# Layout of the embed and layer-top products of the first GNN layer in PSUM: banks, matmul split and the two evacuations

A Trainium2 kernel in raw Bass, reviewed for correctness before it was run.

## The reference

~~~python
import numpy as np
import jax
import jax.numpy as jnp
def _softmax(x, axis=-1):
    return jax.nn.softmax(x, axis=axis)
def _gelu(x):
    return jax.nn.gelu(x, approximate=True)
def _silu(x):
    return jax.nn.silu(x)
def _sigmoid(x):
    return jax.nn.sigmoid(x)
def _layernorm(x, axis=-1, eps=1e-05):
    m = jnp.mean(x, axis=axis, keepdims=True)
    v = jnp.var(x, axis=axis, keepdims=True)
    return (x - m) / jnp.sqrt(v + eps)
def _scatter_add(tgt, idx, src, axis=0):
    return tgt.at[idx].add(src)
def _segment_sum(src, seg, n):
    return jax.ops.segment_sum(src, seg, n)
kernel_name = 'mk_adj_preln_d2_adj_r2_1636cf'
def setup_inputs(seed: int=0):
    np.random.seed(seed)
    _w = jnp.asarray
    def _rec_inputs():
        import jax
        import jax.numpy as jnp
        _gk = jax.random.key(seed)
        x = -4.645e-05 + 0.05002 * jax.random.normal(jax.random.fold_in(_gk, 1), (4096, 128), jnp.float32)
        _a = jax.random.bernoulli(jax.random.fold_in(_gk, 2), 0.000976562, (4096, 4096))
        _a = jnp.logical_or(_a, jnp.swapaxes(_a, -1, -2))
        _a = jnp.logical_or(_a, jnp.eye(4096, dtype=bool))
        _af = _a.astype(jnp.float32)
        _af = _af / jnp.maximum(_af.sum(-1, keepdims=True), 1.0)
        adj = _af
        return (x, adj)
    x, adj = _rec_inputs()
    def _L0_gnn_setup():
        import jax, jax.numpy as jnp
        import numpy as np
        EPS = 1e-07
        MAX_TANH = 1.0 - 1e-06
        def _norm(v):
            return jnp.maximum(jnp.linalg.norm(v, axis=-1, keepdims=True), EPS)
        def log_map_zero(y):
            n = _norm(y)
            return jnp.arctanh(jnp.clip(n, 0.0, MAX_TANH)) * y / n
        def exp_map_zero(v):
            n = _norm(v)
            return jnp.tanh(n) * v / n
        def h_add(x, y):
            xy = jnp.sum(x * y, axis=-1, keepdims=True)
            x2 = jnp.sum(x * x, axis=-1, keepdims=True)
            y2 = jnp.sum(y * y, axis=-1, keepdims=True)
            num = (1.0 + 2.0 * xy + y2) * x + (1.0 - x2) * y
            den = 1.0 + 2.0 * xy + x2 * y2
            return num / jnp.maximum(den, EPS)
        def h_mul(x, W):
            return exp_map_zero(log_map_zero(x) @ W)
        key = jax.random.key(seed)
        k1, k2, k3, k4 = jax.random.split(key, 4)
        N, F_IN, F_OUT = (4096, 128, 128)
        x = 0.05 * jax.random.normal(k1, (N, F_IN), dtype=jnp.float32)
        a = (jax.random.uniform(k2, (N, N)) < 0.01).astype(jnp.float32)
        adj = a / jnp.maximum(a.sum(axis=1, keepdims=True), 1.0)
        lim_e = np.sqrt(6.0 / (F_IN + F_IN)) * np.sqrt(2.0)
        lim_l = np.sqrt(6.0 / (2 * F_IN + F_OUT)) * np.sqrt(2.0)
        embed = jax.random.uniform(k3, (F_IN, F_IN), minval=-lim_e, maxval=lim_e, dtype=jnp.float32)
        layer = jax.random.uniform(k4, (2 * F_IN, F_OUT), minval=-lim_l, maxval=lim_l, dtype=jnp.float32)
        embed_bias = jnp.zeros((F_IN,), dtype=jnp.float32)
        layer_bias = jnp.zeros((F_OUT,), dtype=jnp.float32)
        return {'x': x, 'adj': adj, 'embed': embed, 'layer': layer, 'embed_bias': embed_bias, 'layer_bias': layer_bias}
    _L0_gnn_all = _L0_gnn_setup()
    _L0_gnn_in = {k: v for k, v in _L0_gnn_all.items() if k in ('embed', 'layer', 'embed_bias', 'layer_bias')}
    del _L0_gnn_all
    def _L1_gnn_setup():
        import jax, jax.numpy as jnp
        import numpy as np
        N = 4096
        F_IN = 128
        F_OUT = 128
        BLOCK = 64
        def _graph_pool(out, adj):
            neg = jnp.asarray(jnp.finfo(out.dtype).min, out.dtype)
            def body(_, adj_blk):
                masked = jnp.where(adj_blk[:, :, None] != 0, out[None, :, :], neg)
                return (None, jnp.max(masked, axis=1))
            _, blocks = jax.lax.scan(body, None, adj.reshape(N // BLOCK, BLOCK, N))
            return blocks.reshape(N, out.shape[-1])
        key = jax.random.key(seed)
        k_in, k_adj, k_w, k_b = jax.random.split(key, 4)
        x = jax.random.normal(k_in, (N, F_IN), dtype=jnp.float32)
        adj = (jax.random.uniform(k_adj, (N, N)) < 0.01).astype(jnp.float32)
        adj = adj.at[jnp.arange(N), jnp.arange(N)].set(1.0)
        stdv = 1.0 / np.sqrt(F_OUT)
        weight = jax.random.uniform(k_w, (F_IN, F_OUT), minval=-stdv, maxval=stdv, dtype=jnp.float32)
        bias = jax.random.uniform(k_b, (F_OUT,), minval=-stdv, maxval=stdv, dtype=jnp.float32)
        return {'input': x, 'adj': adj, 'weight': weight, 'bias': bias}
    _L1_gnn_all = _L1_gnn_setup()
    _L1_gnn_in = {k: v for k, v in _L1_gnn_all.items() if k in ('weight', 'bias')}
    del _L1_gnn_all
    return {'x': x, 'adj': adj, 'L0_gnn_embed': _L0_gnn_in['embed'], 'L0_gnn_layer': _L0_gnn_in['layer'], 'L0_gnn_embed_bias': _L0_gnn_in['embed_bias'], 'L0_gnn_layer_bias': _L0_gnn_in['layer_bias'], 'L1_gnn_weight': _L1_gnn_in['weight'], 'L1_gnn_bias': _L1_gnn_in['bias']}
def reference(x, adj, L0_gnn_embed, L0_gnn_layer, L0_gnn_embed_bias, L0_gnn_layer_bias, L1_gnn_weight, L1_gnn_bias):
    import jax
    import jax.numpy as jnp
    def _L0_gnn_ref(x, adj, embed, layer, embed_bias, layer_bias):
        import jax, jax.numpy as jnp
        import numpy as np
        EPS = 1e-07
        MAX_TANH = 1.0 - 1e-06
        def _norm(v):
            return jnp.maximum(jnp.linalg.norm(v, axis=-1, keepdims=True), EPS)
        def log_map_zero(y):
            n = _norm(y)
            return jnp.arctanh(jnp.clip(n, 0.0, MAX_TANH)) * y / n
        def exp_map_zero(v):
            n = _norm(v)
            return jnp.tanh(n) * v / n
        def h_add(x, y):
            xy = jnp.sum(x * y, axis=-1, keepdims=True)
            x2 = jnp.sum(x * x, axis=-1, keepdims=True)
            y2 = jnp.sum(y * y, axis=-1, keepdims=True)
            num = (1.0 + 2.0 * xy + y2) * x + (1.0 - x2) * y
            den = 1.0 + 2.0 * xy + x2 * y2
            return num / jnp.maximum(den, EPS)
        def h_mul(x, W):
            return exp_map_zero(log_map_zero(x) @ W)
        h = h_mul(x, embed)
        h = h_add(h, embed_bias[None, :])
        neigh = exp_map_zero(adj @ log_map_zero(h))
        out = h_mul(jnp.concatenate((x, neigh), axis=1), layer)
        out = h_add(out, layer_bias[None, :])
        return out
    def _L1_gnn_ref(input, adj, weight, bias):
        import jax, jax.numpy as jnp
        import numpy as np
        N = 4096
        F_IN = 128
        F_OUT = 128
        BLOCK = 64
        def _graph_pool(out, adj):
            neg = jnp.asarray(jnp.finfo(out.dtype).min, out.dtype)
            def body(_, adj_blk):
                masked = jnp.where(adj_blk[:, :, None] != 0, out[None, :, :], neg)
                return (None, jnp.max(masked, axis=1))
            _, blocks = jax.lax.scan(body, None, adj.reshape(N // BLOCK, BLOCK, N))
            return blocks.reshape(N, out.shape[-1])
        h = input @ weight
        out = jnp.maximum(adj @ h + bias, 0.0)
        return _graph_pool(out, adj)
    h = jnp.maximum(_layernorm(x, axis=-1), 0.0)
    x = x + _L0_gnn_ref(h, adj, L0_gnn_embed, L0_gnn_layer, L0_gnn_embed_bias, L0_gnn_layer_bias)
    h = jnp.maximum(_layernorm(x, axis=-1), 0.0)
    x = x + _L1_gnn_ref(h, adj, L1_gnn_weight, L1_gnn_bias)
    return x
_drawn_inputs = setup_inputs
def setup_inputs(seed=0):
    import zlib
    import numpy as np
    out = dict(_drawn_inputs(seed))
    spreads = {'L0_gnn_embed_bias': (0.0, 0.1), 'L0_gnn_layer_bias': (0.0, 0.1)}
    factors = {}
    for name, (base, spread) in spreads.items():
        noise = np.random.default_rng([zlib.crc32(name.encode()), seed]).standard_normal(out[name].shape)
        drawn = base * np.exp(spread * noise) if base else spread * noise
        out[name] = jnp.asarray(drawn.astype(out[name].dtype))
    for name, factor in factors.items():
        out[name] = (out[name] * factor).astype(out[name].dtype)
    return out
~~~

## The kernel before

This version failed with a data race:

~~~text
PsumBankConflict: PSUM bank conflict (core 0): Activation READ(ps) and the earlier DVE READ(ps) both use PSUM bank 2, partitions 0-31, and nothing orders them: the earlier instruction is DVE instruction #25 and engine Activation is only synchronized with DVE instructions through #22. Two engines may not access one 2048-byte PSUM bank within the same 32-partition quadrant at the same time, reads included and whether or not their bytes overlap (here partitions 0-127 on DVE and 0-127 on Activation): the bank is one single-ported RAM per partition and the hardware does not arbitrate. On trn2 the NEFF runs to completion and NRT reports TRAINIUM_NC_ERROR_TYPE_PSUM_COLLISION (NRT_EXEC_COMPLETED_WITH_ERR, code 1004), a colliding read can return corrupted data and a colliding Activation or DVE write is mostly dropped; measured for every pairing of a PE write, an Activation read or write and a DVE read or write in one block, clean across quadrants and across banks. Order the two with a semaphore wait, or put them on different banks. (neuron-cc's scheduler fences such pairs, in a pass concourse does not run; Tile serializes the accesses to each PSUM bank.)
Prior Instruction I-1990 : DVE TensorCopy wait:S[mmg_ok]>=1 out=[dt.float32@Q_set:[[4096, 128], [1, 512]]] in=[dt.float32@ps_set+1152:[[4096, 128], [256, 4], [1, 128]]]  update:S[q_ok]++1
[cut]
~~~

Parts that the change does not touch are left out, as marked.

~~~python
from contextlib import ExitStack
import concourse.bass as bass
from concourse import mybir
F32 = mybir.dt.float32
BF16 = mybir.dt.bfloat16
U32 = mybir.dt.uint32
I32 = mybir.dt.int32
ALU = mybir.AluOpType
ACT = mybir.ActivationFunctionType
AX_X = mybir.AxisListType.X
P = 128
N = 4096
F = 128
T = N // P
GT = 4
G = T // GT
GC = GT * F
CW = 512
NB = N // CW
CJ = 8
NC = T // CJ
CH = 2
NK = T // CH
TOP = 8
SLOTS = 32
CAND = NK * TOP
DEG = SLOTS + 1
PAIR = 2
RINGP = 4
JF = 1088
MAX_ITER = SLOTS * (T // PAIR) // RINGP
FLT_MAX = 3.4028234663852886e38
EPS = 1e-7
EPS2 = EPS * EPS
MAX_TANH = 1.0 - 1e-6
LN_EPS = 1e-5
SERIES_BELOW = 0.25
TANH_SERIES = [-1382.0 / 155925, 62.0 / 2835, -17.0 / 315, 2.0 / 15, -1.0 / 3, 1.0]
ATANH_SERIES = [1.0 / 13, 1.0 / 11, 1.0 / 9, 1.0 / 7, 1.0 / 5, 1.0 / 3, 1.0]
def build_gnn(nc, x, adj, adj_blocks, embed, layer, embed_bias, layer_bias, weight, bias, out):
    with ExitStack() as ctx:
        def sb(name, shape, dt=F32):
            return ctx.enter_context(nc.sbuf_tensor(name, shape, dt))
        def sem(name):
            return ctx.enter_context(nc.semaphore(name))
        pool_table = nc.dram_tensor("pool_table", [N + 1, F], F32, kind="Internal").ap()
        x_mid = nc.dram_tensor("x_mid", [N, F], F32, kind="Internal").ap()
        sorted_lists = nc.dram_tensor("sorted_lists", [N, SLOTS + 1], U32, kind="Internal").ap()
        X = sb("X", [P, T * F])
        S = sb("S", [P, T * F])
        GH = sb("GH", [P, T * F])
        Q = sb("Q", [P, T * F])
        TT = sb("TT", [P, T * F])
        V = sb("V", [P, T * F])
        ring = sb("ring", [P, NC, CJ, CW])
        cand_blk = sb("cand_blk", [P, GT, NK, TOP])
        cand = sb("cand", [P, T, CAND])
        rT = sb("rT", [P, 2, GC])
        out_t = rT[:, 0, :]
        rows_out = rT[:, 1, :].rearrange("p (t f) -> p t f", t=GT)
        w_cat = sb("w_cat", [P, 2 * F])
        w_bot = sb("w_bot", [P, F])
        w_l1 = sb("w_l1", [P, F])
# ... lines 64 to 102 left out
        R = {n: sb("r_" + n, [P, T]) for n in names}
        b2e = sb("b2e", [P, 1])
        b2l = sb("b2l", [P, 1])
        ps = ctx.enter_context(nc.psum_tensor("ps", [P, 8, 512], F32))
# ... lines 107 to 122 left out
        mmg_ok = sem("mmg_ok")
        g_ok = sem("g_ok")
        q_ok = sem("q_ok")
        gb_ok = sem("gb_ok")
        sq3_ok = sem("sq3_ok")
# ... lines 128 to 193 left out
        y4_out = sem("y4_out")
        def grp(a, g):
            return a[:, g * GC:(g + 1) * GC]
        def grp3(a, g):
            return grp(a, g).rearrange("p (t f) -> p t f", t=GT)
        def bank3(b):
            return ps[:, b, :].rearrange("p (t f) -> p t f", t=GT)
        def per_row(r, g):
            return R[r][:, g * GT:(g + 1) * GT].unsqueeze(2).to_broadcast([P, GT, F])
# ... lines 203 to 212 left out
        def _(sp):
            for i in range(4):
                n = T // 4
                sp.dma_start(X[:, i * n * F:(i + 1) * n * F].rearrange("p (t f) -> p t f", f=F),
                             x_rows[:, i * n:(i + 1) * n, :]).then_inc(x_in[i], 16)
            for dst, src in ((w_cat[:, 0:F], embed), (w_cat[:, F:2 * F], layer[0:F, :]), (w_bot[:, :], layer[F:2 * F, :]),
                             (w_l1[:, :], weight),
                             (eb[:, :], embed_bias.rearrange("(a f) -> a f", a=1).to_broadcast([P, F])),
# ... lines 221 to 275 left out
        def _(pool):
# ... lines 277 to 294 left out
            for g in range(G):
                pool.wait_ge(nm_ok, g + 1)
                g_.tensor_tensor(grp3(S, g), grp3(X, g), per_row("nm", g), ALU.add).then_inc(cen_ok, 1)
            for g in range(G):
                pool.wait_ge(g_ok, g + 1)
                pool.wait_ge(vs_ok, g + 1)
                g_.tensor_tensor(grp3(TT, g), grp3(GH, g), per_feature(eb), ALU.mult).then_inc(gb_ok, 1)
            pool.wait_ge(ab_ok, 1)
            for g in range(G):
                g_.tensor_tensor(grp3(S, g), per_feature(eb), per_row("be", g), ALU.mult).then_inc(bb_ok, 1)
            pool.wait_ge(a12_ok, 1)
            for g in range(G):
                g_.tensor_tensor(grp3(S, g), grp3(Q, g), per_row("a1", g), ALU.mult).then_inc(qa_ok, 1)
            for g in range(G):
                pool.wait_ge(z_ok, g + 1)
                g_.tensor_tensor(grp3(V, g), grp3(TT, g), per_feature(lb), ALU.mult).then_inc(zlb_ok, 1)
            pool.wait_ge(ab2_ok, 1)
            for g in range(G):
                g_.tensor_tensor(grp3(V, g), per_feature(lb), per_row("be", g), ALU.mult).then_inc(lbb_ok, 1)
            for g in range(G):
                pool.wait_ge(nm2_ok, g + 1)
                g_.tensor_tensor(grp3(S, g), grp3(X, g), per_row("nm", g), ALU.add).then_inc(cen2_ok, 1)
            pool.wait_ge(h_ready, G)
            g_.iota(deg_i, pattern=[[1, DEG], [0, T]], base=0, channel_multiplier=0).then_inc(deg_ok, 1)
            with pool.Fori(0, NB) as ib:
                pool.wait_ge(outt_ok, ib + 1)
                g_.tensor_copy(V[:, bass.ds(ib * CW, CW)], out_t).then_inc(outt_kept, 1)
            pool.wait_ge(rank_ok, 1)
            for t in range(T):
                g_.indirect_dma_start(out=sorted_lists, out_offset=bass.IndirectOffsetOnAxis(ap=rank_u[:, t:t + 1], axis=0),
                                      in_=lists[:, t, :], in_offset=None).then_inc(scattered, 16)
            pool.wait_ge(slists_in, 16)
            pool.wait_ge(x2_out, 16)
            for t in range(T):
                g_.indirect_dma_start(out=Q[:, t * F:(t + 1) * F], out_offset=None, in_=x_mid,
                                      in_offset=bass.IndirectOffsetOnAxis(ap=slists[:, t, SLOTS:SLOTS + 1], axis=0))\
                    .then_inc(xs_in, 16)
            pool.wait_ge(flag_ready, 1)
            pool.wait_ge(jobs_ready, 1)
            pool.wait_ge(table_done, 1)
            flagged = pool.value_load(flag_i[0:1, 0:1], min_val=0, max_val=1)
            n_iter = pool.value_load(jobs_n[0:1, 0:1], min_val=1, max_val=MAX_ITER)
            with pool.If(flagged < 1):
                with pool.Fori(0, n_iter) as it:
                    for s in range(RINGP):
                        pool.wait_ge(stage_ok[s], it + 1)
                        for a in range(PAIR):
                            c = s * PAIR + a
                            g_.indirect_dma_start(out=got[:, (s * PAIR + a) * F:(s * PAIR + a + 1) * F], out_offset=None, in_=pool_table,
                                                  in_offset=bass.IndirectOffsetOnAxis(ap=stage[:, c:c + 1], axis=0))\
                                .then_inc(got_in[c], 16)
                for t in range(T):
                    pool.wait_ge(y_ok, t // GT + 1)
                    g_.indirect_dma_start(out=out, out_offset=bass.IndirectOffsetOnAxis(ap=slists[:, t, SLOTS:SLOTS + 1], axis=0),
                                          in_=S[:, t * F:(t + 1) * F], in_offset=None).then_inc(y_out, 16)
                pool.wait_ge(y_out, 16 * T)
            with pool.Else():
                pool.nop()
            pool.nop()
        @block.scalar
        def _(act):
            a_ = nc.scalar
            n_asked = [0]
            n_answered = [0]
            def ask():
                n_asked[0] += 1
                act.wait_ge(asked, n_asked[0])
            def answer(ins):
                n_answered[0] += 1
                ins.then_inc(answered, 1)
            def root():
                ask()
                answer(a_.activation(R["mid"][:, :], R["ask"][:, :], ACT.Ln))
                act.wait_ge(answered, n_answered[0])
                answer(a_.activation(R["ans"][:, :], R["mid"][:, :], ACT.Exp, scale=0.5))
            def exp_m2():
                ask()
                answer(a_.activation(R["ans"][:, :], R["ask"][:, :], ACT.Exp, scale=-2.0))
            def two_logs():
                ask()
                answer(a_.activation(R["mid"][:, :], R["ask"][:, :], ACT.Ln, bias=1.0))
                answer(a_.activation(R["ans"][:, :], R["ask"][:, :], ACT.Ln, bias=1.0, scale=-1.0))
            for g in range(G):
                act.wait_ge(cen_ok, g + 1)
                a_.activation(grp(TT, g), grp(S, g), ACT.Square).then_inc(sq1_ok, 1)
                act.wait_ge(relu_ok, g + 1)
                act.wait_ge(sq1_ok, g + 1)
                a_.activation(grp(S, g), grp(V, g), ACT.Square).then_inc(sq2_ok, 1)
                act.wait_ge(trp_ok, g + 1)
                if g >= 2:
                    act.wait_ge(mmg_ok, g - 1)
                a_.activation(rT[:, g % 2, :], ps[:, g % 2, :], ACT.Copy).then_inc(rT_ok, 1)
                act.wait_ge(mmg_ok, g + 1)
                a_.activation(grp3(GH, g), ps[:, 2 + 2 * (g % 2):4 + 2 * (g % 2), :]
                              .rearrange("p b (t w) -> p (b t) w", t=2)[:, :, 0:F], ACT.Copy).then_inc(g_ok, 1)
                act.wait_ge(g_ok, g + 1)
                act.wait_ge(r2_ok, g + 1)
                a_.activation(grp(S, g), grp(GH, g), ACT.Square).then_inc(sq3_ok, 1)
            root()
            root()
            two_logs()
            root()
            exp_m2()
            root()
            two_logs()
            with act.Fori(0, NB) as ib:
                for m in range(NK):
                    if m % (NK // NC) == 0:
                        act.wait_ge(adj_in[m // (NK // NC)], 16 * ib + 16)
                    act.wait_ge(keys_made[m % 2], (NK // 2) * ib + m // 2)
                    j = m % (NK // NC) * CH
                    a_.activation(mask[:, m % 2, :, :], ring[:, m // (NK // NC), j:j + CH, :], ACT.Sign)\
                        .then_inc(mask_ready[m % 2], 1)
                act.wait_ge(acc_made, ib + 1)
                if True:
                    a_.activation(V[:, bass.ds(ib * CW, CW)], ps[:, 0, :], ACT.Copy).then_inc(acc_read, 1)
                    a_.activation(S[:, bass.ds(ib * CW, CW)], ps[:, 0, :], ACT.Square).then_inc(acc_read, 1)
            for g in range(G):
                act.wait_ge(mmq_ok, g + 1)
                a_.activation(grp(GH, g), ps[:, 1 + g % 2, :], ACT.Copy).then_inc(q2_ok, 1)
            root()
            exp_m2()
            root()
            two_logs()
            for g in range(G):
                act.wait_ge(z_ok, g + 1)
                a_.activation(grp(S, g), grp(TT, g), ACT.Square).then_inc(zz_ok, 1)
            root()
            exp_m2()
            for g in range(G):
                act.wait_ge(cen2_ok, g + 1)
                a_.activation(grp(TT, g), grp(S, g), ACT.Square).then_inc(sq4_ok, 1)
                act.wait_ge(trp2_ok, g + 1)
                if g >= 2:
                    act.wait_ge(mmh_ok, g - 1)
                a_.activation(rT[:, g % 2, :], ps[:, 3 + g % 2, :], ACT.Copy).then_inc(rT2_ok, 1)
                act.wait_ge(mmh_ok, g + 1)
                a_.activation(grp(GH, g), ps[:, 5 + g % 2, :], ACT.Copy).then_inc(hraw_ok, 1)
            root()
            def rows_of(ib):
                act.wait_ge(trp3_ok, ib + 1)
                act.wait_ge(rows_out_sem, 16 * ib)
                a_.activation(rows_out, bank3(1), ACT.Copy).then_inc(rows_ok, 1)
            def l1_block(ib, first=False):
                for c in range(NC):
                    act.wait_ge(adj_in[c], 16 * ib + 16 * (NB + 1))
                    act.wait_ge(junk_step, NC * ib + c)
                    a_.activation(S[:, :], ring[:, c, :, :].rearrange("p j w -> p (j w)"), ACT.Relu, scale=-1.0,
                                  accum_out=neg[:, bass.ds(ib * NC + c, 1)]).then_inc(neg_ok, 1)
                    act.wait_ge(neg_ok, NC * ib + c + 1)
                    act.sem_inc(junk_step, 1)
                    if c == 1 and not first:
                        rows_of(ib - 1)
                act.wait_ge(acc1_made, ib + 1)
                act.wait_ge(outt_kept, ib)
                act.wait_ge(trp3_ok, ib)
                a_.activation(out_t, ps[:, 0, :], ACT.Relu, bias=bias_col[:, 0:1]).then_inc(outt_ok, 1)
            l1_block(0, True)
            with act.Fori(1, NB) as ib:
                l1_block(ib)
            rows_of(NB - 1)
        @block.tensor
        def _(pe):
            pe.wait_ge(consts, n_const)
            pe.wait_ge(w_in, 16 * 7)
            for g in range(G):
                pe.wait_ge(relu_ok, g + 1)
                if g >= 2:
                    pe.wait_ge(rT_ok, g - 1)
                for t in range(GT):
                    mm = pe.transpose(ps[:, g % 2, t * F:(t + 1) * F], V[:, (g * GT + t) * F:(g * GT + t + 1) * F], ident[:, :])
                mm.then_inc(trp_ok, 1)
                pe.wait_ge(rT_ok, g + 1)
                if g >= 2:
                    pe.wait_ge(g_ok, g - 1)
                    pe.wait_ge(q_ok, g - 1)
                for t in range(GT):
                    mm = pe.matmul(ps[:, 2 + 2 * (g % 2) + t // 2, (t % 2) * 2 * F:(t % 2 + 1) * 2 * F],
                                   rT[:, g % 2, t * F:(t + 1) * F], w_cat[:, :], start=True, stop=True)
                mm.then_inc(mmg_ok, 1)
            pe.wait_ge(q_ok, G)
            with pe.Fori(0, NB) as ib:
                for m in range(NK):
                    if m % (NK // NC) == 0:
                        pe.wait_ge(adj_in[m // (NK // NC)], 16 * ib + 16)
                    pe.wait_ge(mask_ready[m % 2], (NK // 2) * ib + m // 2 + 1)
                    pe.wait_ge(keys_read[m % 2], (NK // 2) * ib + m // 2)
                    for t in range(GT):
                        for j in range(CH):
                            mm = pe.matmul(ps[:, 4 + 2 * (m % 2) + t // 2,
                                              (t % 2) * CH * P + j * P:(t % 2) * CH * P + (j + 1) * P],
                                           mask[:, m % 2, j, t * P:(t + 1) * P], diag[:, j, :], start=True, stop=True)
                    mm.then_inc(keys_made[m % 2], 1)
                    if m == 0:
                        pe.wait_ge(acc_read, 2 * ib)
                    if m % (GT // CH) == 0:
                        pe.wait_ge(t_ready, m // (GT // CH) + 1)
                    for j in range(CH):
                        jb = m * CH + j
                        mm = pe.matmul(ps[:, 0, :], TT[:, jb * F:(jb + 1) * F],
                                       ring[:, jb // CJ, jb % CJ, :], start=(jb == 0), stop=(jb == T - 1))
                    if m == NK - 1:
                        mm.then_inc(acc_made, 1)
                        pe.wait_ge(acc_made, ib + 1)
                        pe.sem_inc(chunk_used, 1)
                    elif m % (NK // NC) == NK // NC - 1:
                        mm.then_inc(chunk_used, 1)
            pe.wait_ge(acc_read, 2 * NB)
            for t in range(T):
                mm = pe.matmul(ps[:, 0, t:t + 1], S[:, t * P:(t + 1) * P], ones[:, 0:1], start=True, stop=True)
            mm.then_inc(nv2_ok, 1)
            for g in range(G):
                if g >= 2:
                    pe.wait_ge(q2_ok, g - 1)
                for t in range(GT):
                    mm = pe.matmul(ps[:, 1 + g % 2, t * F:(t + 1) * F], V[:, (g * GT + t) * P:(g * GT + t + 1) * P],
                                   w_bot[:, :], start=True, stop=True)
                mm.then_inc(mmq_ok, 1)
            for g in range(G):
                pe.wait_ge(relu2_ok, g + 1)
                if g >= 2:
                    pe.wait_ge(rT2_ok, g - 1)
                for t in range(GT):
                    mm = pe.transpose(ps[:, 3 + g % 2, t * F:(t + 1) * F], V[:, (g * GT + t) * F:(g * GT + t + 1) * F], ident[:, :])
                mm.then_inc(trp2_ok, 1)
                pe.wait_ge(rT2_ok, g + 1)
                if g >= 2:
                    pe.wait_ge(hraw_ok, g - 1)
                for t in range(GT):
                    mm = pe.matmul(ps[:, 5 + g % 2, t * F:(t + 1) * F], rT[:, g % 2, t * F:(t + 1) * F], w_l1[:, :],
                                   start=True, stop=True)
                mm.then_inc(mmh_ok, 1)
            pe.wait_ge(hraw_ok, G)
            def turn_rows(ib):
                pe.wait_ge(outt_ok, ib + 1)
                pe.wait_ge(rows_ok, ib)
                for t in range(GT):
                    mm = pe.transpose(ps[:, 1, t * F:(t + 1) * F], out_t[:, t * P:(t + 1) * P], ident[:, :])
                mm.then_inc(trp3_ok, 1)
            def l1_block(ib, first=False):
                pe.wait_ge(outt_ok, ib)
                for jb in range(T):
                    if jb % CJ == 0:
                        pe.wait_ge(adj_in[jb // CJ], 16 * ib + 16 * (NB + 1))
                    if first and jb % GT == 0:
                        pe.wait_ge(h_ready, jb // GT + 1)
                    mm = pe.matmul(ps[:, 0, :], GH[:, jb * F:(jb + 1) * F], ring[:, jb // CJ, jb % CJ, :],
                                   start=(jb == 0), stop=(jb == T - 1))
                    if jb == T - 1:
                        mm.then_inc(acc1_made, 1)
                        pe.wait_ge(acc1_made, ib + 1)
                        pe.sem_inc(chunk_used, 1)
                    elif jb % CJ == CJ - 1:
                        mm.then_inc(chunk_used, 1)
                    if jb == CJ - 1 and not first:
                        turn_rows(ib - 1)
            l1_block(0, True)
            with pe.Fori(1, 5) as ib:
                l1_block(ib)
            pe.wait_ge(onehot_ok, 1)
            for b, lhs in ((2, below), (5, ones_bf)):
                for k, c in enumerate(range(0, DEG * T, 512)):
                    w = min(512, DEG * T - c)
                    mm = pe.matmul(ps[:, b + k, 0:w], lhs[:, :], onehot[:, c:c + w], start=True, stop=True)
            mm.then_inc(count_ok, 1)
            with pe.Fori(5, NB) as ib:
                l1_block(ib)
            turn_rows(NB - 1)
            pe.wait_ge(flags_ok, 1)
            pe.matmul(ps[:, 0, 0:1], ones[:, :], flags[:, 0:1], start=True, stop=True).then_inc(flagsum_ok, 1)
            pe.wait_ge(flag_ready, 1)
            flagged = pe.value_load(flag_i[0:1, 0:1], min_val=0, max_val=1)
            with pe.If(flagged > 0):
                pe.wait_ge(dense_ok, 1)
                for t in range(T):
                    if t >= 2:
                        pe.wait_ge(y4_ok, t - 1)
                    pe.transpose(ps[:, 2 + t % 2, 0:F], TT[:, t * P:(t + 1) * P], ident[:, :]).then_inc(trp4_ok, 1)
            with pe.Else():
                pe.nop()
            pe.nop()
        @block.vector
        def _(dve):
# ... lines 578 to 583 left out
                ins.then_inc(v_step, 1)
                dve.wait_ge(v_step, n_step[0])
            def ts(o, a, s1, s2=None, op0=ALU.mult, op1=None):
                step(v_.tensor_scalar(o, a, s1, s2, op0, op1) if op1 is not None else v_.tensor_scalar(o, a, s1, s2, op0))
            def tt(o, a, b, op):
                step(v_.tensor_tensor(o, a, b, op))
            def stt(o, a, s, b, op0, op1):
                step(v_.scalar_tensor_tensor(out=o, in0=a, scalar=s, in1=b, op0=op0, op1=op1))
            def r(n):
                return R[n][:, :]
            def ask_scalar(steps):
                n_asked[0] += 1
                dve.sem_inc(asked, 1)
                n_answered[0] += steps
                dve.wait_ge(answered, n_answered[0])
            def root(o, a, least):
                ts(r("ask"), r(a), least, None, ALU.max)
                ask_scalar(2)
                step(v_.reciprocal(r("t0"), r("ans")))
                tt(r("t0"), r("t0"), r("ask"), ALU.mult)
                tt(r("t0"), r("t0"), r("ans"), ALU.add)
                ts(r(o), r("t0"), 0.5)
            def blend(o, n, n_sq, series, exact):
                ts(r("t1"), r(n_sq), SERIES_BELOW ** 2, None, ALU.min)
                ts(r("t2"), r("t1"), series[0])
                for c in series[1:-1]:
                    stt(r("t2"), r("t2"), c, r("t1"), ALU.add, ALU.mult)
                ts(r("t2"), r("t2"), series[-1], None, ALU.add)
                tt(r("t2"), r("t2"), r(exact), ALU.subtract)
                stt(r("t2"), r(n), SERIES_BELOW, r("t2"), ALU.is_lt, ALU.mult)
                tt(r(o), r("t2"), r(exact), ALU.add)
            def tanh_over(o, n, n_sq):
                ts(r("ask"), r(n), 1.0)
                ask_scalar(1)
                ts(r("t0"), r("ans"), 1.0, None, ALU.add)
                tt(r("t0"), r("t0"), r(n), ALU.mult)
                step(v_.reciprocal(r("t0"), r("t0")))
                ts(r("t3"), r("ans"), -1.0, 1.0, ALU.mult, ALU.add)
                tt(r("t3"), r("t3"), r("t0"), ALU.mult)
                blend(o, n, n_sq, TANH_SERIES, "t3")
            def atanh_over(o, n, n_sq):
                ts(r("ask"), r(n), MAX_TANH, None, ALU.min)
                ask_scalar(2)
                tt(r("t3"), r("mid"), r("ans"), ALU.subtract)
                step(v_.reciprocal(r("t0"), r(n)))
                stt(r("t3"), r("t3"), 0.5, r("t0"), ALU.mult, ALU.mult)
                blend(o, n, n_sq, ATANH_SERIES, "t3")
            def mobius(sq, dot, b2):
                tt(r("t1"), r("kap"), r(dot), ALU.mult)
                ts(r("t1"), r("t1"), 2.0, 1.0, ALU.mult, ALU.add)
                tt(r("t2"), r("kap"), r("kap"), ALU.mult)
                tt(r("t2"), r("t2"), r(sq), ALU.mult)
                stt(r("t3"), r("t2"), b2[:, 0:1], r("t1"), ALU.mult, ALU.add)
                ts(r("t3"), r("t3"), EPS, None, ALU.max)
                step(v_.reciprocal(r("t3"), r("t3")))
                ts(r("t1"), r("t1"), b2[:, 0:1], None, ALU.add)
                tt(r("t1"), r("t1"), r("kap"), ALU.mult)
                tt(r("al"), r("t1"), r("t3"), ALU.mult)
                ts(r("t2"), r("t2"), -1.0, 1.0, ALU.mult, ALU.add)
                tt(r("be"), r("t2"), r("t3"), ALU.mult)
            def group_means(g, ok):
                step(v_.tensor_reduce(rows("mu", g), grp3(X, g), AX_X, ALU.add))
                v_.tensor_scalar(rows("nm", g), rows("mu", g), -1.0 / F, None, ALU.mult).then_inc(ok, 1)
            def inverse_deviation():
                ts(r("t4"), r("vs"), 1.0 / F, LN_EPS, ALU.mult, ALU.add)
                root("t4", "t4", LN_EPS / 2)
                step(v_.reciprocal(r("rstd"), r("t4")))
            dve.wait_ge(consts, n_const)
            step(v_.tensor_copy(base[:, :], base_i))
            step(v_.tensor_copy(iota_pf[:, 0:1], iota_p[:, :]))
            ts(iota_pf[:, 1:2], iota_pf[:, 0:1], float(P), None, ALU.add)
            for j in range(CH):
                ts(diag[:, j, :], ident[:, :], iota_pf[:, j:j + 1], None, ALU.mult)
            for g in range(G):
                if g % 2 == 0:
                    dve.wait_ge(x_in[g // 2], 16)
                group_means(g, nm_ok)
            for g in range(G):
                dve.wait_ge(cen_ok, g + 1)
                v_.tensor_scalar(grp(V, g), grp(S, g), 0.0, None, ALU.max).then_inc(relu_ok, 1)
                dve.wait_ge(sq1_ok, g + 1)
                v_.tensor_reduce(rows("vs", g), grp3(TT, g), AX_X, ALU.add).then_inc(vs_ok, 1)
                dve.wait_ge(sq2_ok, g + 1)
                v_.tensor_reduce(rows("r2", g), grp3(S, g), AX_X, ALU.add).then_inc(r2_ok, 1)
                dve.wait_ge(mmg_ok, g + 1)
                v_.tensor_copy(grp3(Q, g), ps[:, 2 + 2 * (g % 2):4 + 2 * (g % 2), :]
                               .rearrange("p b (t w) -> p (b t) w", t=2)[:, :, F:2 * F]).then_inc(q_ok, 1)
                dve.wait_ge(gb_ok, g + 1)
                v_.tensor_reduce(rows("gb", g), grp3(TT, g), AX_X, ALU.add)
                dve.wait_ge(sq3_ok, g + 1)
                step(v_.tensor_reduce(rows("g2", g), grp3(S, g), AX_X, ALU.add))
            for b, b2 in ((eb, b2e), (lb, b2l)):
                step(v_.tensor_tensor(keys2[:, 0, :], b[:, :], b[:, :], ALU.mult))
                step(v_.tensor_reduce(b2[:, 0:1], keys2[:, 0, :], AX_X, ALU.add))
            inverse_deviation()
            tt(r("n0sq"), r("rstd"), r("rstd"), ALU.mult)
            tt(r("n0sq"), r("n0sq"), r("r2"), ALU.mult)
            root("n0", "n0sq", EPS2)
            atanh_over("c0", "n0", "n0sq")
            tt(r("s0"), r("c0"), r("rstd"), ALU.mult)
            tt(r("nsq"), r("s0"), r("s0"), ALU.mult)
            tt(r("nsq"), r("nsq"), r("g2"), ALU.mult)
            root("nv", "nsq", EPS2)
            tanh_over("th", "nv", "nsq")
            tt(r("kap"), r("th"), r("s0"), ALU.mult)
            mobius("g2", "gb", b2e)
            tt(r("t1"), r("al"), r("g2"), ALU.mult)
            tt(r("t2"), r("be"), r("gb"), ALU.mult)
            stt(r("t1"), r("t2"), 2.0, r("t1"), ALU.mult, ALU.add)
            tt(r("nsq"), r("t1"), r("al"), ALU.mult)
            tt(r("t2"), r("be"), r("be"), ALU.mult)
            stt(r("nsq"), r("t2"), b2e[:, 0:1], r("nsq"), ALU.mult, ALU.add)
            root("n1", "nsq", EPS2)
            atanh_over("c1", "n1", "nsq")
            tt(r("al"), r("al"), r("c1"), ALU.mult)
            step(v_.tensor_tensor(r("be"), r("be"), r("c1"), ALU.mult))
            dve.sem_inc(ab_ok, 1)
            for g in range(G):
                step(v_.tensor_tensor(grp3(TT, g), grp3(GH, g), per_row("al", g), ALU.mult))
                dve.wait_ge(bb_ok, g + 1)
                v_.tensor_tensor(grp(TT, g), grp(TT, g), grp(S, g), ALU.add).then_inc(t_ready, 1)
            with dve.Fori(0, NB) as ib:
                dve.wait_ge(cand_kept, ib)
                for m in range(NK):
                    dve.wait_ge(keys_made[m % 2], (NK // 2) * ib + m // 2 + 1)
                    for t in range(GT):
                        ins = v_.max(cand_blk[:, t, m, :], ps[:, 4 + 2 * (m % 2) + t // 2,
                                                              (t % 2) * CH * P:(t % 2 + 1) * CH * P])
                    ins.then_inc(keys_read[m % 2], 1)
                for u in range(2):
                    dve.wait_ge(keys_read[u], (NK // 2) * ib + NK // 2)
                v_.tensor_copy(cand[:, bass.ds(ib * GT, GT), :], cand_blk[:, :, :, :].rearrange("p t m k -> p t (m k)"))\
                    .then_inc(cand_kept, 1)
            dve.wait_ge(nv2_ok, 1)
            step(v_.tensor_copy(r("nsq"), ps[:, 0, 0:T]))
            root("nv", "nsq", EPS2)
            tanh_over("th", "nv", "nsq")
            tt(r("t4"), r("th"), r("th"), ALU.mult)
            tt(r("t4"), r("t4"), r("nsq"), ALU.mult)
            tt(r("nsq"), r("t4"), r("n0sq"), ALU.add)
            root("n1", "nsq", EPS2)
            atanh_over("c1", "n1", "nsq")
            tt(r("a1"), r("c1"), r("rstd"), ALU.mult)
            tt(r("a2"), r("c1"), r("th"), ALU.mult)
            dve.sem_inc(a12_ok, 1)
            for g in range(G):
                dve.wait_ge(q2_ok, g + 1)
                step(v_.tensor_tensor(grp3(TT, g), grp3(GH, g), per_row("a2", g), ALU.mult))
                dve.wait_ge(qa_ok, g + 1)
                v_.tensor_tensor(grp(TT, g), grp(TT, g), grp(S, g), ALU.add).then_inc(z_ok, 1)
            for g in range(G):
                dve.wait_ge(zz_ok, g + 1)
                v_.tensor_reduce(rows("z2", g), grp3(S, g), AX_X, ALU.add)
                dve.wait_ge(zlb_ok, g + 1)
                step(v_.tensor_reduce(rows("zl", g), grp3(V, g), AX_X, ALU.add))
            root("n1", "z2", EPS2)
            tanh_over("kap", "n1", "z2")
            mobius("z2", "zl", b2l)
            dve.sem_inc(ab2_ok, 1)
            for g in range(G):
                step(v_.tensor_tensor(grp3(TT, g), grp3(TT, g), per_row("al", g), ALU.mult))
                dve.wait_ge(lbb_ok, g + 1)
                step(v_.tensor_tensor(grp(TT, g), grp(TT, g), grp(V, g), ALU.add))
                step(v_.tensor_tensor(grp(X, g), grp(X, g), grp(TT, g), ALU.add))
                dve.sem_inc(x2_ok, 1)
                group_means(g, nm2_ok)
            for g in range(G):
                dve.wait_ge(cen2_ok, g + 1)
                v_.tensor_scalar(grp(V, g), grp(S, g), 0.0, None, ALU.max).then_inc(relu2_ok, 1)
                dve.wait_ge(sq4_ok, g + 1)
                step(v_.tensor_reduce(rows("vs", g), grp3(TT, g), AX_X, ALU.add))
            inverse_deviation()
            for g in range(G):
                dve.wait_ge(hraw_ok, g + 1)
                v_.tensor_tensor(grp3(GH, g), grp3(GH, g), per_row("rstd", g), ALU.mult).then_inc(h_ready, 1)
            steps = 10
            with dve.Fori(0, T) as t:
# ... lines 761 to 782 left out
            W = DEG * T
# ... lines 784 to 790 left out
            for b, dst in ((2, pre), (5, tot)):
                for q, c in enumerate(range(0, W, 512)):
                    w = min(512, W - c)
                    step(v_.tensor_copy(dst[:, c:c + w], ps[:, b + q, 0:w]))
            step(v_.tensor_tensor_scan(inc, tot, tot, 0.0, ALU.add, ALU.bypass))
            tt(pre, pre, inc, ALU.add)
# ... lines 797 to 834 left out
            dve.wait_ge(flagsum_ok, 1)
            ts(flag_i[:, :], ps[0:1, 0, 0:1], 0.0, None, ALU.is_gt)
            dve.sem_inc(flag_ready, 1)
            flagged = dve.value_load(flag_i[0:1, 0:1], min_val=0, max_val=1)
            n_iter = dve.value_load(jobs_n[0:1, 0:1], min_val=1, max_val=MAX_ITER)
            with dve.If(flagged < 1):
# ... lines 841 to 855 left out
                for g in range(G):
                    v_.tensor_tensor(grp(S, g), grp(TT, g), grp(Q, g), ALU.add).then_inc(f_step, 1)
                    dve.wait_ge(f_step, g + 1)
                    v_.tensor_tensor(grp3(S, g), grp3(S, g), pen[:, g * GT:(g + 1) * GT].unsqueeze(2).to_broadcast([P, GT, F]),
                                     ALU.add).then_inc(y_ok, 1)
            with dve.Else():
# ... lines 862 to 878 left out
                for t in range(T):
                    dve.wait_ge(trp4_ok, t + 1)
                    v_.tensor_tensor(S[:, t * F:(t + 1) * F], ps[:, 2 + t % 2, 0:F], X[:, t * F:(t + 1) * F], ALU.add)\
                        .then_inc(y4_ok, 1)
            dve.nop()
_INS = ["x", "adj", "adj_blocks", "L0_gnn_embed", "L0_gnn_layer", "L0_gnn_embed_bias", "L0_gnn_layer_bias",
        "L1_gnn_weight", "L1_gnn_bias"]
def kernel(**inputs):
# ... lines 887 to 896 left out
    for name in _INS:
        a = _np.ascontiguousarray(given[name])
        arrays[f"in_{name}_dram"] = a
        args.append(nc.dram_tensor(f"in_{name}_dram", a.shape, _mybir.dt.from_np(a.dtype), kind="ExternalInput").ap())
    args.append(nc.dram_tensor("out_dram", (n, 128), _mybir.dt.float32, kind="ExternalOutput").ap())
# ... lines 902 to 905 left out
~~~

## The change

For each group of four row tiles, the tensor engine multiplies the transposed rows by the two weight halves in `w_cat`. The embed product goes to one PSUM bank and the layer-top product to its neighbour, with the pair alternating between groups. ScalarE then copies the first bank whole into `GH` while VectorE copies the second whole into `Q`. The two evacuations can run at the same time without sharing a bank.

~~~diff
--- before.py
+++ after.py
@@ -384,10 +384,9 @@
                 if g >= 2:
                     act.wait_ge(mmg_ok, g - 1)
                 a_.activation(rT[:, g % 2, :], ps[:, g % 2, :], ACT.Copy).then_inc(rT_ok, 1)
                 act.wait_ge(mmg_ok, g + 1)
-                a_.activation(grp3(GH, g), ps[:, 2 + 2 * (g % 2):4 + 2 * (g % 2), :]
-                              .rearrange("p b (t w) -> p (b t) w", t=2)[:, :, 0:F], ACT.Copy).then_inc(g_ok, 1)
+                a_.activation(grp(GH, g), ps[:, 2 + 2 * (g % 2), :], ACT.Copy).then_inc(g_ok, 1)
                 act.wait_ge(g_ok, g + 1)
                 act.wait_ge(r2_ok, g + 1)
                 a_.activation(grp(S, g), grp(GH, g), ACT.Square).then_inc(sq3_ok, 1)
             root()
@@ -468,10 +467,11 @@
                 if g >= 2:
                     pe.wait_ge(g_ok, g - 1)
                     pe.wait_ge(q_ok, g - 1)
                 for t in range(GT):
-                    mm = pe.matmul(ps[:, 2 + 2 * (g % 2) + t // 2, (t % 2) * 2 * F:(t % 2 + 1) * 2 * F],
-                                   rT[:, g % 2, t * F:(t + 1) * F], w_cat[:, :], start=True, stop=True)
+                    for w in range(2):
+                        mm = pe.matmul(ps[:, 2 + w + 2 * (g % 2), t * F:(t + 1) * F], rT[:, g % 2, t * F:(t + 1) * F],
+                                       w_cat[:, w * F:(w + 1) * F], start=True, stop=True)
                 mm.then_inc(mmg_ok, 1)
             pe.wait_ge(q_ok, G)
             with pe.Fori(0, NB) as ib:
                 for m in range(NK):
@@ -665,10 +665,9 @@
                 v_.tensor_reduce(rows("vs", g), grp3(TT, g), AX_X, ALU.add).then_inc(vs_ok, 1)
                 dve.wait_ge(sq2_ok, g + 1)
                 v_.tensor_reduce(rows("r2", g), grp3(S, g), AX_X, ALU.add).then_inc(r2_ok, 1)
                 dve.wait_ge(mmg_ok, g + 1)
-                v_.tensor_copy(grp3(Q, g), ps[:, 2 + 2 * (g % 2):4 + 2 * (g % 2), :]
-                               .rearrange("p b (t w) -> p (b t) w", t=2)[:, :, F:2 * F]).then_inc(q_ok, 1)
+                v_.tensor_copy(grp(Q, g), ps[:, 3 + 2 * (g % 2), :]).then_inc(q_ok, 1)
                 dve.wait_ge(gb_ok, g + 1)
                 v_.tensor_reduce(rows("gb", g), grp3(TT, g), AX_X, ALU.add)
                 dve.wait_ge(sq3_ok, g + 1)
                 step(v_.tensor_reduce(rows("g2", g), grp3(S, g), AX_X, ALU.add))
~~~

## The check

The check is the build for the chip, then a run in the instruction-level simulator with its race detector on. The run must end, and the outputs must be finite and agree with the reference within bounds. The ways it can end:

A. it passes
B. a data race: two accesses to the same memory (SBUF, PSUM or DRAM) that nothing orders, a PSUM bank conflict among them
C. a semaphore race: a wait that different increments can meet, or an increment or clear that is not ordered with a wait and can change what the wait sees
D. deadlock or hang: instructions wait on each other for ever, whether the build finds the cycle, the simulator stops, or the run times out
E. NaN or inf turns up in an output or on the way
F. wrong values: finite, but they differ from the reference by more than the check allows
G. a read of memory that was never written or still holds another tile's data, or an access out of bounds
H. the build refuses the kernel: no space, an operand or instruction that the hardware rules do not allow, or a check of the builder such as low-precision accumulation
I. the chip stops the program with an error

## The review, before the run

**Banks in the changed loop.** Matmuls write `ps[:, 2 + w + 2 * (g % 2), ...]`: banks 2 and 3 for even g, 4 and 5 for odd g. ScalarE reads `ps[:, 2 + 2 * (g % 2), :]`, which is 2 or 4. VectorE reads `ps[:, 3 + 2 * (g % 2), :]`, which is 3 or 5. The sets are disjoint, so the reported ScalarE/VectorE pair is gone. The Trainium skill's page "PSUM — Partial Sum Buffer" treats collisions per bank and quadrant, and different banks are clean. ScalarE's other reads here are banks 0 and 1, which VectorE does not touch in this loop.

**Reuse over trips.** Group g rewrites the pair of group g-2 after `pe.wait_ge(g_ok, g - 1)` and `pe.wait_ge(q_ok, g - 1)`, so both readers are covered. Transposes reuse bank `g % 2` after `rT_ok >= g-1`. ScalarE rewrites `rT` after `mmg_ok >= g-1`. `mmg_ok` still rises once per group, on the last of eight in-order matmuls (t=3, w=1). `g_ok` and `q_ok` each end at 8.

**Least trusted place: leaving the loop.** PE waits only `q_ok >= G`, then writes banks 4 and 5 at m=0, and ScalarE's last `GH` read (g=7) is bank 4. No direct `g_ok` wait stands there. However, PE first waits `mask_ready[0] >= 1`. ScalarE issues that mask after `act.wait_ge(g_ok, g + 1)` has reached 8, so the read is ordered through ScalarE. Bank 0 is free because PE waited `rT_ok >= 8`.

**Layout and shapes.** Bank columns `t*F:(t+1)*F` match `grp(GH, g)` and `grp(Q, g)`, both [128, 512]. w=0 selects `embed` and w=1 selects `layer[0:F]`, as before. All 512 columns are written before either read.

**Written bits.** Four `start=True` matmuls share a bank. Each is a complete one-matmul group, and a later start clears bits but not data. `mmq` uses the same pattern.

**Later PSUM phases:**
- Keys use banks 4–7, guarded by `keys_made` and `keys_read`. ScalarE reads only bank 0 there.
- Both accumulator reads are on ScalarE, with `acc_read >= 2 * ib` before the rewrite.
- `nsq` reads bank 0 on VectorE while `mmq` uses banks 1 and 2. The next write of bank 0 follows `relu2_ok`, which VectorE raises later.
- The second normalisation uses banks 3/4 and 5/6. `relu2_ok` orders VectorE's old key reads before both.
- The L1 loop uses bank 0 with `outt_ok` and bank 1 with `rows_ok`. Counts use banks 2–7, read by VectorE while ScalarE stays on 0 and 1.
- The flag sum writes bank 0 after `turn_rows(NB - 1)` has waited for `outt_ok`.

**SBUF in the loop.** `S[g]` goes Pool, then VectorE and ScalarE reads, then ScalarE squares, ordered by `cen_ok`, `relu_ok`, `sq1_ok` and `r2_ok`. Pool overwrites `TT[g]` after `vs_ok` and `g_ok`. `Q` is next read by Pool after `a12_ok`, far behind the copy on VectorE.

**Deadlock.** The ask sequence matches on both sides: seven requests before the adjacency loop, then four, two and one. In the changed loop no engine waits on a later group.

**Numerics.** Each column block gets the same K=128 product as the wide matmul. Nothing else changes value.

The remaining doubt is in the omitted list sorting, ranking and gather code, which the earlier failure at VectorE instruction 25 never reached.

Chances: A 0.76, B 0.10, C 0.02, D 0.03, E 0.01, F 0.04, G 0.02, H 0.01, I 0.01.

Forecast: A

## The result

The version passed the check.

## Why

**What the earlier run decides.** The earlier version stopped on a bank conflict. The VectorE read printed there waits for `mmg_ok` at 1, which among VectorE's copies in this loop only group 0 asks for. Its input starts at element 1152 of `ps`, which is 2·512 + 128: bank 2, second quarter. It takes four blocks of 128 at a step of 256, so it spans banks 2 and 3. The ScalarE read of the same group took the other quarters of the same two banks. Both waited only for `mmg_ok`, so nothing ordered them. Disjoint columns did not help, because the rule goes by bank and quadrant.

**What replaced it.** The matmuls now write `ps[:, 2 + w + 2 * (g % 2), t * F:(t + 1) * F]`. The embed half lands in bank 2 or 4, and the layer half in bank 3 or 5. ScalarE reads `ps[:, 2 + 2 * (g % 2), :]` and VectorE reads `ps[:, 3 + 2 * (g % 2), :]`. The two reads may still overlap in time, but never in one bank.

**Reuse of a pair.** Group 2 returns to banks 2 and 3. Before that, PE waits at `pe.wait_ge(g_ok, g - 1)` and `pe.wait_ge(q_ok, g - 1)`, here for 1 each, so both copies of group 0 are done. Group 1 needs no such wait because it has banks 4 and 5. An index of `2 + w + (g % 2)` would have put group 1's embed product in bank 3, where VectorE reads group 0. That reuse would have rested on `pe.wait_ge(relu_ok, g + 1)`, which VectorE raises for group 1 after its copy for group 0.

**The count.** `mm.then_inc(mmg_ok, 1)` stands outside both loops and hangs on the last of eight matmuls. TensorE completes matmuls in order, so one increment per group stands for all eight. Inside the `t` loop it would have risen four times per group, and group 0's copies could have started after a quarter of the products.

**Shared bank, several `start=True`.** Four products fill each bank side by side. Each is complete in one matmul over K=128, and a later start takes only written bits, not data. Had the contraction been split into partial sums interleaved across these blocks, one start could have lost another block's sum.

**Values.** `w_cat[:, w * F:(w + 1) * F]` gives `embed` for w=0 and the top of `layer` for w=1. `GH` takes the first and `Q` the second, as before. Block t sits at columns t·128, which is where `grp(GH, g)` and `grp(Q, g)` expect it. Exchanging the two bank numbers in the reads alone would have put the wrong product in each tensor.

**Leaving the loop.** Of the last two copies, PE waits directly only for VectorE's, with `pe.wait_ge(q_ok, G)`, before the key matmuls reuse banks 4 to 7. The last `GH` copy, group 7, reads bank 4. It is covered by `pe.wait_ge(mask_ready[m % 2], ...)`: ScalarE issues its first mask after its own wait for `g_ok` at 8. If another engine built the masks, that engine's own order behind `g_ok` at 8 would have to be checked instead.

**Not settled.** No run isolates any one of these waits. The slips above are not run. The shown text does not tell which branch of `flagged` was taken, so the pass need not have exercised both. The sorting and ranking code is largely left out, and the pass is the only evidence for it.

## On a chip

By the Trainium skill's page "PSUM — Partial Sum Buffer", engines on different banks run clean, so the two copies should not collide on trn2; no chip run is shown. The page "ScalarE: Activation LUTs" gives `exp` an error budget of 400 ULP and lists none for `ln`, so how `Ln` and `Exp` agree with the reference on silicon stays open. Nothing shown speaks for timing, with eight narrow matmuls per group in place of four wide ones.

## The review in hindsight

The forecast of a pass was right. The deciding step was writing out the three bank formulas for even and odd groups and finding ScalarE on 2 or 4 and VectorE on 3 or 5. That removes the pair which the earlier run reported.

The step that most deserved the effort was the loop exit. The review saw "No direct `g_ok` wait stands there" and did not stop at that. It followed the order through `mask_ready` and ScalarE's own wait for `g_ok` at 8, which is what closes bank 4.

There is one real gap. Its list of later PSUM phases leaves out the branch for `flagged > 0`, where PE transposes into `ps[:, 2 + t % 2, 0:F]` and VectorE reads it back. The visible lines would have closed it: PE waits `flag_ready`, which VectorE raises after its count reads, and `pe.wait_ge(y4_ok, t - 1)` guards each reuse from t=2 on.

## What to carry to other kernels

When two engines evacuate the same matmul result, list the banks each one reads; unordered accesses to disjoint columns of one bank and quadrant can still collide, reads included. Giving each reader its own bank removes the need for a wait between them, but the writer must still be ordered after both readers before it reuses the pair. After such a change, recheck the loop exit, where the next phase may wait for only one reader and depend on another engine's program order for the other. Check also that each `start=True` product sharing a bank and quadrant is complete, in one matmul or in several, before the next start there.
